# A change to a kernel

A Trainium2 kernel in raw Bass. Each change is traced through the code before it is run; then its result is given, and at the end why.

## The inputs

From the reference program:

~~~python
kernel_name = 'mk_early_fusion_d1_tok_img768_r4_19c204'
~~~

The reference program's inputs, by name, type and shape:

~~~text
x: float32 [16, 3, 96, 96]
txt: float32 [16, 77, 192]
L0_tok_proj_w: float32 [192, 768]
L0_tok_proj_b: float32 [192]
L0_attn_w_qkv: float32 [192, 576]
L0_attn_b_qkv: float32 [576]
L0_attn_scale: float32 [12]
L0_attn_w_proj: float32 [192, 192]
L0_attn_b_proj: float32 [192]
L0_ffn_posembed: float32 [16, 192]
L0_ffn_pos_w: float32 [192, 192]
L0_ffn_pos_b: float32 [192]
L0_ffn_gate_w: float32 [192, 192]
L0_ffn_gate_b: float32 [192]
L0_ffn_eg_w: float32 [16, 96, 192]
L0_ffn_eu_w: float32 [16, 96, 192]
L0_ffn_ed_w: float32 [16, 192, 192]
L0_ffn_sg_w: float32 [192, 384]
L0_ffn_su_w: float32 [192, 384]
L0_ffn_sd_w: float32 [384, 192]
L0_ffn_ln_g: float32 [192]
L0_ffn_ln_b: float32 [192]
L0_ffn_m1_w: float32 [192, 192]
L0_ffn_m1_b: float32 [192]
L0_ffn_m2_w: float32 [192, 192]
L0_ffn_m2_b: float32 [192]
~~~

## The kernel

This version passes the check below. Parts that the changes do not touch are left out, as marked.

~~~python
from contextlib import ExitStack
import concourse.bass as bass
from concourse import mybir
F32 = mybir.dt.float32
BF16 = mybir.dt.bfloat16
U16 = mybir.dt.uint16
ALU = mybir.AluOpType
ACT = mybir.ActivationFunctionType
AX_X = mybir.AxisListType.X
IMAGES, CHANNELS, SIDE, PATCH = 16, 3, 96, 16
PATCHES = (SIDE // PATCH) ** 2
TEXT = 77
TOK = PATCHES + TEXT
# ... lines 14 to 16 left out
D = 192
HALF = D // 2
HEADS, DH = 12, 16
HG = HEADS // 4
EXPERTS = 16
# ... lines 22 to 32 left out
REST = TOKENS - TILES * TILE
# ... lines 34 to 42 left out
MASKED = -1.0e30
EPS1, EPS2 = 1e-5, 1e-6
# ... lines 45 to 50 left out
MISC_B, XG_B, GU_B, Y_B, CODE_B = 0, 3, 4, 5, 6
# ... lines 52 to 63 left out
REST_DOWNS = {OCT * block_no(t, g) + o + DOWN_LAG for t, g, o in REST_SPOTS}
# ... lines 65 to 67 left out
PERIOD = 58
# ... lines 69 to 80 stand in the diff
    return [step for step in range(s2 + 11, s2 + 19) if step % OCT != PREPARE][0:3]
def attention_steps():
    at, used = {}, set(REST_DOWNS)
# ... lines 84 to 87 left out
        for stage in REST_OF if i < AHEAD else STAGES:
# ... lines 89 to 91 left out
                step = max(step, exp_steps(at[i, "s2"])[int(stage[1])] + 1)
# ... lines 93 to 97 left out
ATT_PE = attention_steps()
ORDER = FIRST + sorted(ATT_PE, key=ATT_PE.get)
NTH = {pair: k + 1 for k, pair in enumerate(ORDER)}
# ... lines 101 to 107 left out
        ATT_MORE[_i, f"s{_c}"] = exp_steps(ATT_PE[_i, "s2"])[_c]
PE_STAGE = {step: pair for pair, step in ATT_PE.items()}
OUT_STAGE = {step + 1: pair for pair, step in ATT_PE.items()}
MORE_STAGE = {}
# ... lines 112 to 118 stand in the diff
            assert (block, r // ROUNDS, r % ROUNDS) not in spots
# ... lines 120 to 124 left out
def bank_of(i, stage):
    k = NTH[i, stage] - 1
    return FIRST_BANKS[k % len(FIRST_BANKS)] if k < len(FIRST) else MISC_B
# ... lines 128 to 133 left out
FIRST_GATES = {(0, 3): (2, 0), (0, 7): (2, 1), (1, 1): (3, 0), (1, 3): (3, 1)}
# ... lines 135 to 143 left out
    spots = []
# ... lines 145 to 154 left out
    at = {}
# ... lines 156 to 163 left out
    at = {OCT * n + o: (1,) + pair for (n, o), pair in FIRST_GATES.items()}
# ... lines 165 to 170 left out
    at = {OCT * block_no(t + 1, 1) + o: (t, what) for t in range(1, TILES + 1) for o, what in offsets.items()}
# ... lines 172 to 176 left out
LAST_UNITS = [UNIT_AT[AFTER + spot] for spot in TAIL_SPOTS]
LAST_BANKS = [GU_B, CODE_B, CODE_B + 1, LOOK_B[0]]
FINAL_PE_AT, FINAL_ACT_AT, FINAL_POOL_AT = (final_steps(FINAL_PE, REST_PE), final_steps(FINAL_ACT, REST_ACT),
                                            final_steps(FINAL_POOL, REST_POOL))
UNIT_NTH = {UNIT_AT[step][0:2]: k + 1 for k, step in enumerate(sorted(UNIT_AT))}
FINALS = [FINAL_ACT_AT[step][0] for step in sorted(FINAL_ACT_AT) if FINAL_ACT_AT[step][1] == "y"]
FINAL_NTH = {t: k + 1 for k, t in enumerate(FINALS)}
# ... lines 184 to 199 stand in the diff
                                          [(s, ("final",) + x) for s, x in FINAL_PE_AT.items()])]
# ... lines 201 to 220 left out
def start(t):
# ... lines 222 to 229 stand in the diff
    norm_d = nc.dram_tensor("norm_d", [TOKENS, D], F32, kind="Internal").ap()
    normt_d = nc.dram_tensor("normt_d", [HALF, 2, TOKENS], F32, kind="Internal").ap()
    rest_d = nc.dram_tensor("rest_d", [TILE, D], F32, kind="Internal").ap()
    digit_d = nc.dram_tensor("digit_d", [2, 2, 2, TILE, COLS], BF16, kind="Internal").ap()
    with ExitStack() as ctx:
        def sb(name, shape, dt=F32):
            return ctx.enter_context(nc.sbuf_tensor(name, shape, dt))
        def sem(name):
            return ctx.enter_context(nc.semaphore(name))
        ident = sb("ident", [128, 128])
        wgate = sb("wgate", [HALF + 1, 2, EXPERTS, D])
# ... lines 241 to 244 left out
        gatew = sb("gatew", [HALF + 1, 2, D])
        pe_col = sb("pe_col", [HALF, 2, EXPERTS])
        rows = sb("rows", [128, OCT, COLS], BF16)
# ... lines 248 to 252 left out
        powers = sb("powers", [128, 8])
        ps = ctx.enter_context(nc.psum_tensor("ps", [128, 8, 512], F32))
        wpatch = sb("wpatch", [128, PCH, D])
        bpatch = sb("bpatch", [1, D])
        wqk = sb("wqk", [128, 2, 2 * HG, 128])
        wv = sb("wv", [128, 2, D])
        wo = sb("wo", [128, 2, D])
        maskb = sb("maskb", [TOK, 4, TOK], BF16)
# ... lines 261 to 265 left out
        xn = sb("xn", [TOK, D])
        xt = sb("xt", [128, 2, TOK])
        qt = sb("qt", [128, HG, TOK])
        kz = sb("kz", [128, HG, 4, TOK])
        v = sb("v", [TOK, HEADS, DH + 1])
        score = sb("score", [TOK, HG, 4, TOK])
        probt = sb("probt", [TOK, HEADS, TOK])
        mix = sb("mix", [TOK, HEADS, DH + 1])
        o_s = xn
        ot = sb("ot", [128, 2, TOK])
        h2 = sb("h2", [TOK, D])
# ... lines 277 to 282 stand in the diff
        keys_rest = keys[:, BPT - 1, 0:BANDS]
# ... lines 284 to 314 left out
        st1 = sb("st1", [HALF + 1, 2, TILE])
# ... lines 316 to 322 stand in the diff
        pe_row = early[0:EXPERTS, 960:960 + D]
        pstat = early[0:EXPERTS, 1152:1156]
        codef = early[:, 1156:1156 + 128]
# ... lines 326 to 335 stand in the diff
        zeroed, scaled_q, pe_max, pe_norm, gates_set = (sem("zeroed"), sem("scaled_q"), sem("pe_max"), sem("pe_norm"), sem("gates_set"))
        pe_mm, pe_exp, pe_col_ready, masked, placed_w = sem("pe_mm"), sem("pe_exp"), sem("pe_col_ready"), sem("masked"), sem("placed_w")
        att_done, misc_out, gu_out = sem("att_done"), sem("misc_out"), sem("gu_out")
        att_mean, att_square, att_var, att_rstd, att_norm = (sem("att_mean"), sem("att_square"), sem("att_var"), sem("att_rstd"),
                                                             sem("att_norm"))
        att_max, att_exp, att_rinv, att_o = sem("att_max"), sem("att_exp"), sem("att_rinv"), sem("att_o")
        tok_out, norm_out, normt_out = sem("tok_out"), sem("norm_out"), sem("normt_out")
        nt_gate_in, nt_mlp_in, resid_in, nt_rest_in, rest_out = (sem("nt_gate_in"), sem("nt_mlp_in"), sem("resid_in"),
                                                                 sem("nt_rest_in"), sem("rest_out"))
        packed, gated = sem("packed"), sem("gated")
# ... lines 346 to 358 left out
        shift_ready, yn_ready, y_turned = sem("shift_ready"), sem("yn_ready"), sem("y_turned")
        tanh_ready, half_st1 = sem("tanh_ready"), sem("half_st1")
# ... lines 361 to 367 stand in the diff
            return ps[0:HALF, bank_of(i, stage), 0:256].rearrange("p (k j) -> p k j", k=2)[:, :, 0:TOK]
        def width_of(tm, e):
# ... lines 370 to 375 stand in the diff
            return GU_NTH["gate", t, g, pair]
        with nc.Block() as block:
            @block.sync
            def _(sp):
                def load_image(i):
                    if i >= 2:
                        sp.wait_ge(att_done, NTH[i - 2, "embed"])
                    sp.dma_start(patch[:, i % 2], patches[i]).then_inc(patch_in[i % 2], 16)
# ... lines 384 to 390 stand in the diff
                                     bass.AP(tensor=first.tensor, offset=first.offset,
                                             ap=[list(first.ap[0]), [0, PACK], list(first.ap[1])])).then_inc(rest_out, 16)
                    sp.dma_start(norm_d[at, :], hs[:]).then_inc(norm_out, 16)
# ... lines 394 to 399 stand in the diff
                    sp.dma_start(normt_d[:, :, at], hst[:]).then_inc(normt_out, 16)
# ... lines 401 to 481 left out
                sp.dma_start(wpatch[:], w_patch).then_inc(embed_in, 16)
# ... lines 483 to 491 stand in the diff
                sp.dma_start(codef[32:64], code_in[32:64, 1, :]).then_inc(late_in, 16)
# ... lines 493 to 514 left out
            def _(dve):
# ... lines 516 to 519 left out
                nc.vector.memset(xt[HALF:128, :, :], 1.0).then_inc(zeroed_first, 1)
# ... lines 521 to 561 stand in the diff
                    dve.sem_clear(chains[pair])
                def close_block(n):
                    close_pair(1 if experts_of(n) > 2 else 0)
                    if n == LAST:
                        src = idx[:, n % 2].rearrange("p e r -> p (e r)")
# ... lines 567 to 576 left out
                def slot(t, g):
# ... lines 578 to 580 left out
                    for pair in range(many // 2):
# ... lines 582 to 589 left out
                        for r in range(ROUNDS):
# ... lines 591 to 604 left out
                            if r == 0 and pair:
# ... lines 606 to 614 stand in the diff
                            found.then_inc(ranked, 1)
# ... lines 616 to 664 left out
            def _(act):
# ... lines 666 to 672 stand in the diff
                        nc.scalar.activation(xt[0:HALF], turn_view(i, stage), ACT.Copy).then_inc(misc_out, 1)
                    if stage == "q":
# ... lines 675 to 681 stand in the diff
                        ins.then_inc(misc_out, 1)
# ... lines 683 to 689 stand in the diff
                        c = int(stage[1])
# ... lines 691 to 705 stand in the diff
                            act.wait_ge(normt_out, 16 * i)
                        def to_gate():
                            mine, at = (slice(REST, TOK), 0) if i == 0 else (slice(0, REST + TILE - TOK), TOK - REST)
                            many = mine.stop - mine.start
                            nc.scalar.activation(nt_gate[0:HALF, :, at:at + many], turn_view(i, stage)[:, :, mine],
# ... lines 711 to 717 stand in the diff
                def attend_more(i, stage):
                    if stage in ("embed", "proj"):
                        k = 0 if stage == "embed" else 1
                        act.wait_ge(att_mean, LN[i, stage])
                        if k and i:
                            act.wait_ge(norm_out, 16 * i)
                        if k and i == 1:
                            act.wait_ge(rest_out, 16)
                        nc.scalar.activation((hs if k else xn)[:], h2[:] if k else h[:, i % 2, :], ACT.Square, bias=stat[:, 2 * (i % 2) + k, 1:2],
                                             accum_out=stat[:, 2 * (i % 2) + k, 2:3]).then_inc(att_square, 1)
                    if stage[0] == "s":
                        c = int(stage[1])
                        act.wait_ge(att_max, SCORED[i, stage])
                        for j in range(4):
                            ins = nc.scalar.activation(score[:, c][:, j, :], score[:, c][:, j, :], ACT.Exp,
                                                       bias=nmax[:, 4 * c + j:4 * c + j + 1])
                        ins.then_inc(att_exp, 1)
# ... lines 735 to 853 left out
                def final(t, what):
# ... lines 855 to 878 left out
                    if what == "out":
                        act.wait_ge(m2_done, FINAL_NTH[t])
                        if FINAL_NTH[t] > 1:
                            act.wait_ge(out_done, 16 * (FINAL_NTH[t] - 1))
# ... lines 883 to 911 stand in the diff
                        nc.scalar.activation(codew[:], codef, ACT.Copy).then_inc(placed_w, 1)
# ... lines 913 to 927 left out
                    if (i, stage) == (2, "embed"):
                        keys_out(1, 0, 1)
# ... lines 930 to 937 stand in the diff
# ... lines 938 to 946 left out
# ... lines 947 to 970 stand in the diff
                        pool.wait_ge(att_square, l)
                        nc.gpsimd.tensor_scalar(stat[:, x, 2:3], stat[:, x, 2:3], 1.0 / D, EPS1, ALU.mult, ALU.add).then_inc(att_var, 1)
                        pool.wait_ge(att_var, l)
                        nc.gpsimd.tensor_tensor(stat[:, x, 3:4], stat[:, x, 2:3], powers[0:TOK, 0:1], ALU.pow).then_inc(att_rstd, 1)
                        pool.wait_ge(att_rstd, l)
                        nc.gpsimd.tensor_scalar((hs if k else xn)[:], h2[:] if k else h[:, i % 2, :], stat[:, x, 1:2], stat[:, x, 3:4],
                                                ALU.add, ALU.mult).then_inc(att_norm, 1)
                def hide(tm, u, e):
# ... lines 979 to 987 left out
                    nc.gpsimd.tensor_tensor(turned_s[:, par, :, w], prod_s[:, par, :, w], tanh_s[:, par, :, w],
                                            ALU.mult).then_inc(half_hidden, 1)
# ... lines 990 to 1005 stand in the diff
                    nc.gpsimd.tensor_tensor(dcode[:, 1, 1, w], whole[:, w], dcode[:, 0, 1, w], ALU.subtract).then_inc(parted, 1)
# ... lines 1007 to 1077 left out
                pool.wait_ge(powers_in, 16)
# ... lines 1079 to 1086 stand in the diff
                for step in range(2):
# ... lines 1088 to 1093 stand in the diff
                        pe.wait_ge(misc_out, stage_out(i, stage) - 1)
# ... lines 1095 to 1101 stand in the diff
                        nc.tensor.matmul(whole, ident[0:TOK, 0:TOK], text[:, par, :], start=True, stop=False)
# ... lines 1103 to 1105 left out
                        for ch in range(PCH):
# ... lines 1107 to 1124 stand in the diff
                            for x in range(2):
                                ins = nc.tensor.matmul(ps[:, bank, c * TOK:(c + 1) * TOK], wqk[:, x, first + c, :], xt[:, x, :],
# ... lines 1127 to 1133 stand in the diff
                            ins = nc.tensor.matmul(whole, xt[:, x, :], wv[:, x, :], start=(x == 0), stop=(x == 1))
                        ins.then_inc(att_done, 1)
# ... lines 1136 to 1149 stand in the diff
                    if stage == "mix":
# ... lines 1151 to 1162 left out
                def keep_warm(times, bank):
                    for _ in range(times):
                        nc.tensor.matmul(ps[:, bank, 256:384], ident[:], ident[:], start=True, stop=True)
# ... lines 1166 to 1346 left out
                pe.wait_ge(consts_in, CONSTS)
# ... lines 1348 to 1367 stand in the diff
                        keep_warm(WARM_PACKING, Y_B)
# ... lines 1369 to 1375 left out
                        gate(1, 1, 0)
# ... lines 1377 to 1383 stand in the diff
                put(LAST, OCT // QUADS - 1)
# ... lines 1385 to 1419 left out
    w_qk = halves(w_pad.reshape(D, -1), b_pad.reshape(-1), 128).reshape(128, 2, 2 * HG, 128)
# ... lines 1421 to 1437 left out
        scale=g["L0_attn_scale"], w_v=halves(wqkv[:, 2 * D:], bqkv[2 * D:], 128),
# ... lines 1439 to 1457 left out
~~~

## The check

Each version is built for the chip and then run in the instruction-level simulator with its race detector on. The run must end, and the outputs must be finite and agree with the reference within bounds. A version can fail by a data race, a semaphore race, a deadlock, NaN or inf, wrong values, a read of memory that it has not written, or a refusal by the build. The simulator fills memory that was never written with NaN and refuses most reads of bytes that still belong to an earlier tile.

## Change 1, to the kernel above

~~~diff
--- before.py
+++ after.py
@@ -69,12 +69,13 @@
 AHEAD = 3
 FREE = {None: [0, 2, 4, 6, 8, 10, 12, 14], 0: [1, 5, 7, 9, 11, 13, 15], 1: [1, 5, 7, 13],
         2: [1, 5, 7, 9, 11, 13, 15], 3: [1, 5, 7, 9, 11, 13, 15]}
-FIRST = [(0, "embed"), (0, "turn_x"), (0, "q"), (0, "k"), (0, "v"), (1, "embed"), (0, "s0"), (0, "s1"), (0, "s2"),
-         (1, "turn_x"), (1, "q"), (0, "t0"), (0, "t1"), (0, "t2"), (0, "mix"), (1, "v"), (0, "turn_o"), (0, "proj"), (1, "k"),
-         (0, "turn_h"), (1, "s0"), (1, "s1"), (1, "s2"), (1, "t0"), (1, "t1"), (1, "t2"), (1, "mix"), (1, "turn_o"), (1, "proj"),
-         (1, "turn_h"), (2, "embed"), (2, "turn_x"), (2, "q"), (2, "k"), (2, "v"), (2, "s0"), (2, "s1"), (2, "s2")]
-FIRST_MORE = {(0, "s0"): [(1, "embed")], (0, "s1"): [(0, "s0")], (1, "turn_x"): [(0, "s1"), (0, "s2")], (1, "s1"): [(1, "s0")],
-              (1, "s2"): [(1, "s1"), (1, "s2")]}
+FIRST = [(0, "embed"), (1, "embed"), (0, "turn_x"), (0, "k"), (0, "q"), (0, "s0"), (0, "s1"), (0, "s2"), (0, "v"),
+         (1, "turn_x"), (0, "t0"), (0, "t1"), (1, "q"), (0, "t2"), (0, "mix"), (0, "turn_o"), (0, "proj"), (1, "k"),
+         (0, "turn_h"), (1, "s0"), (1, "s1"), (1, "s2"), (1, "v"), (1, "t0"), (1, "t1"), (1, "t2"), (1, "mix"), (1, "turn_o"),
+         (1, "proj"), (1, "turn_h"), (2, "embed"), (2, "turn_x"), (2, "q"), (2, "k"), (2, "v"), (2, "s0"), (2, "s1"), (2, "s2")]
+EARLY_NORMS = [(0, "embed"), (1, "embed"), (0, "proj")]
+EARLY_COPIES = (1, "turn_x"), (0, "mix")
+OWN_GATES = 6
 REST_OF = STAGES[STAGES.index("t0"):]
 FIRST_BANKS = [2, XG_B, GU_B, CODE_B, CODE_B + 1, 1]
 def exp_steps(s2):
@@ -112,7 +113,7 @@
 for _pair, _step in ATT_MORE.items():
     MORE_STAGE.setdefault(_step, []).append(_pair)
 def max_after():
-    spots = {(0, 0, 0): (1, 1), (0, 0, 1): (1, 2), (1, 0, 9): (2, None)}
+    spots = {(0, 0, 1): (1, 2), (1, 0, 9): (2, None)}
     for i in range(AHEAD, IMAGES):
         for c, step in enumerate(exp_steps(ATT_PE[i, "s2"])):
             block, r = divmod(2 * ROUNDS * (step - 3 - PREPARE) // OCT + 2 * (2 * ROUNDS), 2 * ROUNDS)
@@ -184,16 +185,16 @@
 REST_AT = {step + DOWN_LAG: unit[1] for step, unit in UNIT_AT.items() if unit[0] == 0}
 assert set(REST_AT) <= REST_DOWNS
 BEATS = {9: 2, 11: 1, 14: 3}
-WARM_AHEAD = {(0, "embed"): 5, (0, "turn_x"): 1, (1, "turn_x"): 1, (1, "q"): 2, (0, "mix"): 3, (0, "turn_o"): 2, (0, "proj"): 1,
-              (0, "turn_h"): 1, (1, "s0"): 3, (1, "t0"): 1, (1, "t1"): 1, (1, "t2"): 1, (1, "mix"): 2, (1, "turn_o"): 4,
-              (1, "proj"): 1, (1, "turn_h"): 9, (2, "turn_x"): 1, (2, "s0"): 3}
-WARM_POS, WARM_PACKING, WARM_LAST, WARM_TURN, WARM_UP, WARM_FINAL = 6, 2, 9, 5, 2, (9, 3, 5)
+WARM_AHEAD = {(0, "embed"): 5, (1, "embed"): 2, (0, "turn_x"): 4, (0, "s0"): 3, (0, "mix"): 4, (0, "turn_o"): 4,
+              (0, "proj"): 4, (0, "turn_h"): 2, (1, "s0"): 1, (1, "s1"): 2, (1, "s2"): 3, (1, "t0"): 4, (1, "t1"): 5, (1, "t2"): 6,
+              (1, "mix"): 6, (1, "turn_o"): 6, (1, "proj"): 3, (1, "turn_h"): 12, (2, "turn_x"): 1, (2, "s0"): 3}
+WARM_PACKING, WARM_LAST, WARM_TURN, WARM_UP, WARM_FINAL = 4, 9, 5, 2, (9, 3, 5)
 EARLY_GATES = [(0, 0, 0), (1, 0, 0), (1, 0, 1), (1, 1, 0), (1, 1, 1)]
 GU_USES = [("gate",) + use for use in EARLY_GATES]
 GU_USES += [use for step, use in sorted([(s, ("gate",) + x) for s, x in GATE_AT.items()] +
                                         [(s, ("unit", x[0], x[1])) for s, x in UNIT_AT.items()])]
 GU_NTH = {use: k + 1 for k, use in enumerate(GU_USES)}
-MISC_USES = [("stage",) + pair for pair in FIRST]
+MISC_USES = [("stage",) + pair for pair in FIRST if pair not in EARLY_COPIES]
 MISC_USES += [use for step, use in sorted([(s, ("stage",) + x) for s, x in PE_STAGE.items()] +
                                           [(s, ("turn", n)) for s, n in TURN_AT.items()] +
                                           [(s, ("rest", u)) for s, u in REST_AT.items()] +
@@ -222,8 +223,9 @@
     return 0 if t == 0 else REST + (t - 1) * TILE
 def last_image(t):
     return (REST + TILE * t - 1) // TOK
-LN = {pair: k + 1 for k, pair in enumerate(p for p in ORDER if p[1] in ("embed", "proj"))}
+LN = {pair: k + 1 for k, pair in enumerate(p for p in ORDER if p[1] in ("embed", "proj") and p not in EARLY_NORMS)}
 SCORED = {pair: k + 1 for k, pair in enumerate(p for p in ORDER if p[1] in ("s0", "s1", "s2"))}
+EXPED = {pair: nth - 2 * HG for pair, nth in SCORED.items() if pair[0] >= 2}
 def build(nc, patches, txt, w_patch, b_patch, w_qk, scale, w_v, w_o, pos_t, w_pos, w_gate, b_gate, w_shared,
           w_sdown, w_exp, w_down, w_m1, w_m2, cols, ident_in, place_in, code_in, mask_in, out):
     tok_d = nc.dram_tensor("tok_d", [TOKENS, D], F32, kind="Internal").ap()
@@ -277,6 +279,7 @@
         hs = sb("hs", [TOK, D])
         hst = sb("hst", [HALF, 2, TOK])
         stat = sb("stat", [TOK, 4, 4])
+        bstat = sb("bstat", [TOK, 6])
         nmax = sb("nmax", [TOK, HEADS])
         rinv = sb("rinv", [TOK, HEADS])
         keys = sb("keys", [TILE, BPT, GRP, D])
@@ -316,7 +319,6 @@
         m2s = sb("m2s", [TILE, D])
         fin = m2s
         early = looked_s[:].rearrange("p a c -> p (a c)")
-        mask_f = early[0:TOK, 0:4 * TOK]
         w_pos_s = early[0:HALF + 1, 512:512 + 2 * D].rearrange("p (k d) -> p k d", k=2)
         pos_s = early[0:HALF + 1, 896:896 + 2 * EXPERTS].rearrange("p (k e) -> p k e", k=2)
         scl = early[:, 928:928 + HEADS]
@@ -326,10 +328,11 @@
         placef = early[:, 1284:1284 + 144]
         spare = picked[:].rearrange("p a c -> p (a c)")
         nt_packed = spare[0:HALF + 1, 0:2 * BANDS * TILE].rearrange("p (k b e j) -> p k b e j", k=2, b=BANDS, e=PACK)
-        embed_in, qk_in, v_in, mask_in_s, o_in, pe_in, consts_in = (sem("embed_in"), sem("qk_in"), sem("v_in"), sem("mask_in_s"),
+        embed_in, k_in, q_in, v_in, o_in, pe_in, consts_in = (sem("embed_in"), sem("k_in"), sem("q_in"), sem("v_in"),
                                                                     sem("o_in"), sem("pe_in"), sem("consts_in"))
         late_in, powers_in, gate_tile, pos_in = sem("late_in"), sem("powers_in"), sem("gate_tile"), sem("pos_in")
-        zeroed_first = sem("zeroed_first")
+        zeroed_first, mask_set, rows_set = sem("zeroed_first"), sem("mask_set"), sem("rows_set")
+        early_stat, early_norm, early_kz, early_xt, early_rstd = sem("early_stat"), sem("early_norm"), sem("early_kz"), sem("early_xt"), sem("early_rstd")
         weights_in = sem("even_weights_in"), sem("odd_weights_in")
         patch_in = sem("even_patch_in"), sem("odd_patch_in")
         text_in = sem("even_text_in"), sem("odd_text_in")
@@ -361,7 +364,7 @@
         m1_done, st1_ready, m2_done, fin_ready = sem("m1_done"), sem("st1_ready"), sem("m2_done"), sem("fin_ready")
         out_done, out_last = sem("out_done"), sem("out_last")
         code_low, picked_last, doubled = sem("code_low"), sem("picked_last"), sem("doubled")
-        ZEROED_FIRST, ZEROED, QK_IN, POS_IN, PE_IN, CONSTS, LATE = 8, 6, 32, 32, 32, 16, 16 * 10
+        ZEROED_FIRST, ZEROED, Q_IN, POS_IN, PE_IN, CONSTS, LATE = 8, 5, 32, 32, 32, 16, 16 * 10
         def code_base(n, a):
             return 64 * (n % 2) + LOW_P * a
         def turn_view(i, stage):
@@ -370,6 +373,8 @@
             return TILE if tm else GRP * REST if e == "quarter" else REST
         def expert_load(t, m):
             return 2 * (t - 1) + m // 2
+        def banks_free(k):
+            return sum(pair not in EARLY_COPIES for pair in FIRST[0:k - len(FIRST_BANKS)])
         def stage_out(i, stage):
             return MISC_NTH["stage", i, stage]
         def keys_of(t, g, pair):
@@ -384,7 +389,10 @@
                     sp.dma_start(text[PATCHES:TOK, i % 2, :], txt[i]).then_inc(text_in[i % 2], 16)
                 def store_image(i):
                     at = slice(i * TOK, (i + 1) * TOK)
-                    sp.wait_ge(att_norm, LN[i, "proj"])
+                    if i == 0:
+                        sp.wait_ge(early_norm, len(EARLY_NORMS))
+                    else:
+                        sp.wait_ge(att_norm, LN[i, "proj"])
                     if i == 0:
                         first = hs[0:REST, :]
                         sp.dma_start(rest_d.rearrange("(e p) d -> p e d", e=PACK),
@@ -394,6 +402,7 @@
                     sp.dma_start(tok_d[at, :], h2[:]).then_inc(tok_out, 16)
                     if i == 0:
                         sp.wait_ge(zeroed, ZEROED)
+                        sp.wait_ge(rows_set, 1)
                         build_table(0, 0)
                         build_table(0, 1)
                     sp.wait_ge(misc_out, stage_out(i, "turn_h"))
@@ -483,9 +492,8 @@
                 sp.dma_start(text[PATCHES:TOK, 0, :], txt[0]).then_inc(text_in[0], 16)
                 sp.dma_start(bpatch[:], b_patch).then_inc(embed_in, 16)
                 sp.wait_ge(embed_in, 32)
+                load_image(1)
                 sp.dma_start(wv[:], w_v).then_inc(v_in, 16)
-                sp.dma_start(mask_f, mask_in.rearrange("p h j -> p (h j)")).then_inc(mask_in_s, 16)
-                load_image(1)
                 sp.dma_start(wo[:], w_o).then_inc(o_in, 16)
                 load_image(2)
                 sp.dma_start(codef[0:32], code_in[0:32, 0, :]).then_inc(late_in, 16)
@@ -521,41 +529,90 @@
                 nc.vector.memset(v[:], 1.0).then_inc(zeroed_first, 1)
                 nc.vector.memset(ot[HALF:128, :, :], 1.0).then_inc(zeroed_first, 1)
                 nc.vector.memset(kz[:], 0.0).then_inc(zeroed_first, 1)
+                dve.wait_ge(consts_in, CONSTS)
+                eye = ident[0:TOK, 0:TOK]
+                nc.vector.tensor_scalar(maskb[:], bass.AP(tensor=eye.tensor, offset=eye.offset,
+                                                          ap=[list(eye.ap[0]), [0, 4], list(eye.ap[1])]),
+                                        MASKED, None, ALU.mult).then_inc(mask_set, 1)
+                dve.wait_ge(mask_set, 1)
+                nc.vector.memset(maskb[0:1], 0.0).then_inc(mask_set, 1)
                 nc.vector.memset(nt_packed[HALF:HALF + 1], 1.0).then_inc(zeroed, 1)
                 nc.vector.memset(place[:], 0.0).then_inc(zeroed, 1)
                 nc.vector.memset(nt_gate[HALF:HALF + 1, :, :], 1.0).then_inc(zeroed, 1)
                 nc.vector.memset(st1[HALF:HALF + 1, :, :], 2.0).then_inc(zeroed, 1)
                 nc.vector.memset(table[:], 0.0).then_inc(zeroed, 1)
-                dve.wait_ge(qk_in, QK_IN)
+                def early_layer_norm(i, stage):
+                    x, nth = EARLY_NORMS.index((i, stage)), 3 * EARLY_NORMS.index((i, stage))
+                    src = h2[:] if stage == "proj" else h[:, i % 2, :]
+                    dve.wait_ge(misc_out, stage_out(i, stage))
+                    nc.vector.bn_stats(bstat[:], src).then_inc(early_stat, 1)
+                    dve.wait_ge(early_stat, nth + 1)
+                    nc.vector.bn_aggr(stat[:, x, 0:2], bstat[:]).then_inc(early_stat, 1)
+                    dve.wait_ge(early_stat, nth + 2)
+                    nc.vector.tensor_scalar(stat[:, x, 2:3], stat[:, x, 1:2], EPS1, None, ALU.add).then_inc(early_stat, 1)
+                    dve.wait_ge(early_rstd, x + 1)
+                    nc.vector.tensor_scalar((hs if stage == "proj" else xn)[:], src, stat[:, x, 0:1], stat[:, x, 3:4],
+                                            ALU.subtract, ALU.mult).then_inc(early_norm, 1)
+                def early_keys(i):
+                    dve.wait_ge(att_done, NTH[i, "k"])
+                    for j in range(2, 4):
+                        at = slice(32 * j, 32 * j + 32)
+                        nc.vector.tensor_scalar(kz[at, :, j, :], ps[at, bank_of(i, "k"), 0:HG * TOK].rearrange("p (c j) -> p c j", c=HG),
+                                                1.0, None, ALU.mult).then_inc(early_kz, 1)
+                def score_max(i, only=None):
+                    for c in range(HG) if only is None else [only]:
+                        if i < 2:
+                            dve.wait_ge(att_done, NTH[i, f"s{c}"])
+                            src = ps[0:TOK, bank_of(i, f"s{c}"), 0:4 * TOK].rearrange("p (h j) -> p h j", h=4)
+                        else:
+                            dve.wait_ge(misc_out, stage_out(i, f"s{c}"))
+                            src = score[:, c]
+                        nc.vector.tensor_reduce(nmax[:, 4 * c:4 * c + 4], src, AX_X, ALU.max, negate=True).then_inc(att_max, 1)
+                def set_gates(experts):
+                    for e in experts:
+                        for part in range(2):
+                            nc.vector.tensor_scalar(wgate[0:HALF, part, e, :], gatew[0:HALF, part, :], pe_col[:, part, e:e + 1],
+                                                    None, ALU.mult).then_inc(gates_set, 1)
+                early_layer_norm(0, "embed")
+                dve.wait_ge(pe_mm, 1)
+                nc.vector.tensor_reduce(pstat[:, 0:1], ps[0:EXPERTS, MISC_B, 0:D], AX_X, ALU.max, negate=True).then_inc(pe_max, 1)
+                dve.wait_ge(q_in, Q_IN)
                 nc.vector.tensor_tensor(
                     wqk[:, :, 0:HG, :].rearrange("p k c (h d) -> p k (c h) d", h=4),
                     wqk[:, :, 0:HG, :].rearrange("p k c (h d) -> p k (c h) d", h=4),
                     bass.AP(tensor=scl.tensor, offset=scl.offset,
                             ap=[list(scl.ap[0]), [0, 2], [1, HEADS], [0, 32]]), ALU.mult).then_inc(scaled_q, 1)
-                dve.wait_ge(pe_mm, 1)
-                nc.vector.tensor_reduce(pstat[:, 0:1], ps[0:EXPERTS, MISC_B, 0:D], AX_X, ALU.max, negate=True).then_inc(pe_max, 1)
-                nc.vector.memset(rows[:], 1.0).then_inc(zeroed, 1)
+                early_keys(0)
+                early_layer_norm(1, "embed")
                 dve.wait_ge(pe_exp, 1)
                 nc.vector.reciprocal(pstat[:, 2:3], pstat[:, 1:2]).then_inc(pe_norm, 1)
                 dve.wait_ge(pe_norm, 1)
                 nc.vector.tensor_scalar(pe_row, pe_row, pstat[:, 2:3], None, ALU.mult).then_inc(pe_norm, 1)
-                def score_max(i, only=None):
-                    for c in range(HG) if only is None else [only]:
-                        dve.wait_ge(misc_out, stage_out(i, f"s{c}"))
-                        nc.vector.tensor_reduce(nmax[:, 4 * c:4 * c + 4], score[:, c], AX_X, ALU.max, negate=True).then_inc(att_max, 1)
-                def set_gates(experts):
-                    for e in experts:
-                        for part in range(2):
-                            nc.vector.tensor_scalar(wgate[0:HALF, part, e, :], gatew[0:HALF, part, :], pe_col[:, part, e:e + 1],
-                                                    None, ALU.mult).then_inc(gates_set, 1)
                 score_max(0)
+                dve.wait_ge(att_done, NTH[1, "turn_x"])
+                nc.vector.tensor_scalar(xt[0:HALF], turn_view(1, "turn_x"), 1.0, None, ALU.mult).then_inc(early_xt, 1)
                 dve.wait_ge(pe_in, PE_IN)
                 dve.wait_ge(pe_col_ready, 1)
-                set_gates(range(0, EXPERTS // 2))
-                dve.wait_ge(misc_out, stage_out(0, "mix"))
-                nc.vector.reciprocal(rinv[:], mix[:, :, DH]).then_inc(att_rinv, 1)
-                set_gates(range(EXPERTS // 2, EXPERTS))
-                score_max(1, 0)
+                nc.vector.memset(rows[:], 1.0).then_inc(rows_set, 1)
+                dve.wait_ge(att_done, NTH[0, "mix"])
+                mixed = ps[0:TOK, bank_of(0, "mix"), 0:HEADS * (DH + 1)].rearrange("p (h d) -> p h d", h=HEADS)
+                nc.vector.reciprocal(rinv[:], mixed[:, :, DH]).then_inc(att_rinv, 1)
+                dve.wait_ge(att_rinv, 1)
+                nc.vector.tensor_tensor(o_s[:].rearrange("p (h d) -> p h d", h=HEADS), mixed[:, :, 0:DH],
+                                        bass.AP(tensor=rinv[:].tensor, offset=rinv[:].offset,
+                                                ap=[list(rinv[:].ap[0]), [1, HEADS], [0, DH]]), ALU.mult).then_inc(att_o, 1)
+                set_gates(range(0, OWN_GATES // 2))
+                early_layer_norm(0, "proj")
+                dve.wait_ge(att_done, NTH[0, "turn_h"])
+                for k in range(2):
+                    t_ap, p_ap = turn_view(0, "turn_h")[:, k, 0:REST], pe_col[:, k, :]
+                    nc.vector.tensor_tensor(
+                        nt_packed[0:HALF, k].rearrange("p b e j -> p (b e) j"),
+                        bass.AP(tensor=t_ap.tensor, offset=t_ap.offset, ap=[list(t_ap.ap[0]), [0, EXPERTS], [1, REST]]),
+                        bass.AP(tensor=p_ap.tensor, offset=p_ap.offset, ap=[list(p_ap.ap[0]), [1, EXPERTS], [0, REST]]),
+                        ALU.mult).then_inc(packed, 1)
+                early_keys(1)
+                set_gates(range(OWN_GATES // 2, OWN_GATES))
                 LAST_STEP = 2 * (2 * ROUNDS - 1)
                 def close_pair(pair):
                     dve.wait_ge(chains[pair], LAST_STEP)
@@ -606,9 +663,9 @@
                                 close_pair(0)
                             if r == 0 and pair == 0 and n >= 2:
                                 close_block(n - 1)
-                            if (n, pair, r) == (0, 0, 5):
-                                dve.wait_ge(misc_out, stage_out(1, "mix"))
-                                nc.vector.reciprocal(rinv[:], mix[:, :, DH]).then_inc(att_rinv, 1)
+                            if (n, pair, r) == (0, 0, 0):
+                                score_max(1, 0)
+                                score_max(1, 1)
                             if (n, pair, r) in MAX_AFTER:
                                 score_max(*MAX_AFTER[n, pair, r])
                         if pair == many // 2 - 1:
@@ -666,7 +723,10 @@
                 def attend_out(i, stage):
                     bank = bank_of(i, stage)
                     act.wait_ge(att_done, NTH[i, stage])
-                    if stage == "embed":
+                    if stage in ("embed", "proj") and (i, stage) in EARLY_NORMS:
+                        nc.scalar.activation(h2[:] if stage == "proj" else h[:, i % 2, :], ps[0:TOK, bank, 0:D],
+                                             ACT.Copy).then_inc(misc_out, 1)
+                    elif stage == "embed":
                         nc.scalar.activation(h[:, i % 2, :], ps[0:TOK, bank, 0:D], ACT.Copy,
                                              accum_out=stat[:, 2 * (i % 2), 0:1]).then_inc(misc_out, 1)
                     if stage == "turn_x":
@@ -675,7 +735,7 @@
                         nc.scalar.activation(qt[:], ps[:, bank, 0:HG * TOK].rearrange("p (c j) -> p c j", c=HG),
                                              ACT.Copy).then_inc(misc_out, 1)
                     if stage == "k":
-                        for j in range(4):
+                        for j in range(2 if i < 2 else 4):
                             at = slice(32 * j, 32 * j + 32)
                             ins = nc.scalar.activation(kz[at, :, j, :], ps[at, bank, 0:HG * TOK].rearrange("p (c j) -> p c j", c=HG),
                                                        ACT.Copy)
@@ -683,7 +743,14 @@
                     if stage == "v":
                         nc.scalar.activation(v[:, :, 0:DH], ps[0:TOK, bank, 0:D].rearrange("p (h d) -> p h d", h=HEADS),
                                              ACT.Copy).then_inc(misc_out, 1)
-                    if stage[0] == "s":
+                    if stage[0] == "s" and i < 2:
+                        c = int(stage[1])
+                        act.wait_ge(att_max, SCORED[i, stage])
+                        for j in range(4):
+                            ins = nc.scalar.activation(score[:, c][:, j, :], ps[0:TOK, bank, j * TOK:(j + 1) * TOK], ACT.Exp,
+                                                       bias=nmax[:, 4 * c + j:4 * c + j + 1])
+                        ins.then_inc(misc_out, 1)
+                    elif stage[0] == "s":
                         nc.scalar.activation(score[:, int(stage[1])], ps[0:TOK, bank, 0:4 * TOK].rearrange("p (h j) -> p h j", h=4),
                                              ACT.Copy).then_inc(misc_out, 1)
                     if stage in ("t0", "t1", "t2"):
@@ -691,15 +758,13 @@
                         nc.scalar.activation(probt[:, 4 * c:4 * c + 4, :], ps[0:TOK, bank, 0:4 * TOK].rearrange("p (h j) -> p h j", h=4),
                                              ACT.Copy).then_inc(misc_out, 1)
                     if stage == "mix":
-                        if i:
-                            act.wait_ge(att_o, i)
+                        act.wait_ge(att_o, i)
                         nc.scalar.activation(mix[:].rearrange("p h d -> p (h d)"), ps[0:TOK, bank, 0:HEADS * (DH + 1)],
                                              ACT.Copy).then_inc(misc_out, 1)
                     if stage == "turn_o":
                         nc.scalar.activation(ot[0:HALF], turn_view(i, stage), ACT.Copy).then_inc(misc_out, 1)
-                    if stage == "proj":
-                        if i:
-                            act.wait_ge(tok_out, 16 * i)
+                    if stage == "proj" and i:
+                        act.wait_ge(tok_out, 16 * i)
                         nc.scalar.activation(h2[:], ps[0:TOK, bank, 0:D], ACT.Copy, accum_out=stat[:, 2 * (i % 2) + 1, 0:1]).then_inc(misc_out, 1)
                     if stage == "turn_h":
                         if i:
@@ -711,7 +776,7 @@
                                                  ACT.Copy).then_inc(gate_tile, 1)
                         if i == 1:
                             to_gate()
-                            act.wait_ge(packed, 2)
+                        act.wait_ge(packed, 2)
                         nc.scalar.activation(hst[:], turn_view(i, stage), ACT.Copy).then_inc(misc_out, 1)
                         if i == 0:
                             to_gate()
@@ -883,29 +948,28 @@
                         nc.scalar.activation(m2s[:], ps[:, MISC_B, 0:D], ACT.Copy, scale=0.5).then_inc(misc_out, 1)
                 act.dma_start(ident[:], ident_in).then_inc(consts_in, 16)
                 act.wait_ge(embed_in, 32)
-                act.dma_start(wqk[:], w_qk).then_inc(qk_in, 16)
-                act.dma_start(scl, bass.AP(tensor=scale.tensor, offset=0, ap=[[0, 128], [1, HEADS]])).then_inc(qk_in, 16)
+                act.dma_start(wqk[:, :, HG:2 * HG, :], w_qk[:, :, HG:2 * HG, :]).then_inc(k_in, 16)
+                act.dma_start(scl, bass.AP(tensor=scale.tensor, offset=0, ap=[[0, 128], [1, HEADS]])).then_inc(q_in, 16)
+                act.dma_start(wqk[:, :, 0:HG, :], w_qk[:, :, 0:HG, :]).then_inc(q_in, 16)
                 act.wait_ge(zeroed_first, ZEROED_FIRST)
                 nc.scalar.activation(nmax[0:1, 0:1], ones[0:1, 0:1], ACT.Copy)
                 for i, stage in FIRST:
-                    attend_out(i, stage)
-                    if stage in ("embed", "proj") and (i, stage) != (1, "embed"):
+                    if (i, stage) not in EARLY_COPIES:
+                        attend_out(i, stage)
+                    if stage in ("embed", "proj") and (i, stage) not in EARLY_NORMS:
                         attend_more(i, stage)
                     if (i, stage) == (0, "embed"):
                         act.wait_ge(consts_in, CONSTS)
                         nc.scalar.activation(identb[:], ident[:], ACT.Copy).then_inc(masked, 1)
-                    if (i, stage) == (0, "turn_x"):
-                        act.wait_ge(mask_in_s, 16)
-                        nc.scalar.activation(maskb[:].rearrange("p h j -> p (h j)"), mask_f, ACT.Copy).then_inc(masked, 1)
-                    if (i, stage) == (0, "k"):
+                    if (i, stage) == (0, "q"):
                         act.wait_ge(pe_max, 1)
                         nc.scalar.activation(pe_row, ps[0:EXPERTS, MISC_B, 0:D], ACT.Exp, bias=pstat[:, 0:1],
                                              accum_out=pstat[:, 1:2]).then_inc(pe_exp, 1)
-                    if (i, stage) == (0, "s2"):
+                    if (i, stage) == (0, "s0"):
                         act.wait_ge(pe_mm, 2)
                         nc.scalar.activation(pe_col[:], ps[0:HALF, MISC_B, 256:256 + 2 * EXPERTS].rearrange("p (c e) -> p c e", c=2),
                                              ACT.Copy).then_inc(pe_col_ready, 1)
-                    if (i, stage) == (1, "s0"):
+                    if (i, stage) == (0, "turn_h"):
                         keys_out(0, 0, 0)
                     if (i, stage) == (1, "mix"):
                         act.wait_ge(late_in, LATE)
@@ -930,8 +994,6 @@
                         keys_out(1, 1, 0)
                     if (i, stage) == (2, "turn_x"):
                         keys_out(1, 1, 1)
-                    for more in FIRST_MORE.get((i, stage), ()):
-                        attend_more(*more)
                 code_out(0, 0)
                 code_out(0, 1)
                 slots(slot)
@@ -947,24 +1009,28 @@
             @block.gpsimd
             def _(pool):
                 def attend(i, stage):
+                    if (i, stage) in EARLY_NORMS:
+                        x = EARLY_NORMS.index((i, stage))
+                        pool.wait_ge(early_stat, 3 * x + 3)
+                        nc.gpsimd.tensor_tensor(stat[:, x, 3:4], stat[:, x, 2:3], powers[0:TOK, 0:1], ALU.pow).then_inc(early_rstd, 1)
+                        return
                     if stage in ("embed", "proj"):
                         k = 0 if stage == "embed" else 1
                         x = 2 * (i % 2) + k
                         pool.wait_ge(misc_out, stage_out(i, stage))
                         nc.gpsimd.tensor_scalar(stat[:, x, 1:2], stat[:, x, 0:1], -1.0 / D, 0.0, ALU.mult, ALU.add).then_inc(att_mean, 1)
-                    if stage == "mix":
+                    if stage == "mix" and i:
                         pool.wait_ge(misc_out, stage_out(i, stage))
-                        if i >= 2:
-                            minus = powers[0:TOK, 4:5]
-                            nc.gpsimd.tensor_tensor(rinv[:], mix[:, :, DH], bass.AP(tensor=minus.tensor, offset=minus.offset,
-                                                                                    ap=[list(minus.ap[0]), [0, HEADS]]),
-                                                    ALU.pow).then_inc(att_rinv, 1)
+                        minus = powers[0:TOK, 4:5]
+                        nc.gpsimd.tensor_tensor(rinv[:], mix[:, :, DH], bass.AP(tensor=minus.tensor, offset=minus.offset,
+                                                                                ap=[list(minus.ap[0]), [0, HEADS]]),
+                                                ALU.pow).then_inc(att_rinv, 1)
                         pool.wait_ge(att_rinv, i + 1)
                         nc.gpsimd.tensor_tensor(o_s[:].rearrange("p (h d) -> p h d", h=HEADS), mix[:, :, 0:DH],
                                                 bass.AP(tensor=rinv[:].tensor, offset=rinv[:].offset,
                                                         ap=[list(rinv[:].ap[0]), [1, HEADS], [0, DH]]), ALU.mult).then_inc(att_o, 1)
                 def attend_more(i, stage):
-                    if stage in ("embed", "proj"):
+                    if stage in ("embed", "proj") and (i, stage) not in EARLY_NORMS:
                         k = 0 if stage == "embed" else 1
                         x = 2 * (i % 2) + k
                         l = LN[i, stage]
@@ -990,16 +1056,6 @@
                     pool.wait_ge(half_hidden, 2 * before + 2)
                     nc.gpsimd.tensor_tensor(hid[:, par, :, w], prod_s[:, par, :, w], turned_s[:, par, :, w],
                                             ALU.add).then_inc(hidden, 1)
-                def pack():
-                    pool.wait_ge(misc_out, stage_out(0, "turn_h"))
-                    pool.wait_ge(pe_col_ready, 1)
-                    for k in range(2):
-                        t_ap, p_ap = hst[:, k, 0:REST], pe_col[:, k, :]
-                        nc.gpsimd.tensor_tensor(
-                            nt_packed[0:HALF, k].rearrange("p b e j -> p (b e) j"),
-                            bass.AP(tensor=t_ap.tensor, offset=t_ap.offset, ap=[list(t_ap.ap[0]), [0, EXPERTS], [1, REST]]),
-                            bass.AP(tensor=p_ap.tensor, offset=p_ap.offset, ap=[list(p_ap.ap[0]), [1, EXPERTS], [0, REST]]),
-                            ALU.mult).then_inc(packed, 1)
                 def square(n):
                     pool.wait_ge(plain, n + 1)
                     w = slice(0, experts_of(n) * TOP)
@@ -1079,8 +1135,13 @@
                 for i, stage in FIRST:
                     attend(i, stage)
                     attend_more(i, stage)
-                    if (i, stage) == (0, "turn_h"):
-                        pack()
+                    if (i, stage) == (1, "embed"):
+                        pool.wait_ge(pe_in, PE_IN)
+                        pool.wait_ge(pe_col_ready, 1)
+                        for e in range(OWN_GATES, EXPERTS):
+                            for part in range(2):
+                                nc.gpsimd.tensor_scalar(wgate[0:HALF, part, e, :], gatew[0:HALF, part, :], pe_col[:, part, e:e + 1],
+                                                        0.0, ALU.mult, ALU.add).then_inc(gates_set, 1)
                 square(0)
                 slots(slot)
                 hide(*UNIT_AT[AFTER - 1][0:3])
@@ -1088,6 +1149,11 @@
                     final(TILES, step)
             @block.tensor
             def _(pe):
+                def wait_xt(i):
+                    if (i, "turn_x") in EARLY_COPIES:
+                        pe.wait_ge(early_xt, 1)
+                    else:
+                        pe.wait_ge(misc_out, stage_out(i, "turn_x"))
                 def attend(i, stage):
                     k, par, bank = NTH[i, stage], i % 2, bank_of(i, stage)
                     if k > len(FIRST):
@@ -1095,7 +1161,7 @@
                         if k == len(FIRST) + 1:
                             pe.wait_ge(gu_out, len(EARLY_GATES))
                     elif k > len(FIRST_BANKS):
-                        pe.wait_ge(misc_out, k - len(FIRST_BANKS))
+                        pe.wait_ge(misc_out, banks_free(k))
                     whole = ps[0:TOK, bank, 0:D]
                     if stage == "embed":
                         pe.wait_ge(text_in[par], 16 * (i // 2) + 16)
@@ -1107,18 +1173,23 @@
                             nc.tensor.matmul(ps[0:PATCHES, bank, 0:D], patch[:, par, ch, :], wpatch[:, ch, :], start=False, stop=False)
                         nc.tensor.matmul(whole, ones[0:1, 0:TOK], bpatch[:], start=False, stop=True).then_inc(att_done, 1)
                     if stage in ("turn_x", "turn_h", "turn_o"):
+                        made = (i, "proj" if stage == "turn_h" else "embed")
                         if stage == "turn_o":
                             pe.wait_ge(att_o, i + 1)
+                        elif made in EARLY_NORMS:
+                            pe.wait_ge(early_norm, EARLY_NORMS.index(made) + 1)
                         else:
-                            pe.wait_ge(att_norm, LN[i, "embed" if stage == "turn_x" else "proj"])
+                            pe.wait_ge(att_norm, LN[made])
                         src = {"turn_x": xn, "turn_h": hs, "turn_o": o_s}[stage]
                         for c in range(2):
                             ins = nc.tensor.transpose(ps[0:HALF, bank, 128 * c:128 * c + TOK], src[:, HALF * c:HALF * (c + 1)],
                                                       ident[0:TOK, 0:TOK])
                         ins.then_inc(att_done, 1)
                     if stage in ("q", "k"):
-                        pe.wait_ge(misc_out, stage_out(i, "turn_x"))
-                        if (i, stage) == (0, "q"):
+                        wait_xt(i)
+                        if i == 0 and stage == "k":
+                            pe.wait_ge(k_in, 16)
+                        if i == 0 and stage == "q":
                             pe.wait_ge(scaled_q, 1)
                         first = 0 if stage == "q" else HG
                         for c in range(HG):
@@ -1127,7 +1198,7 @@
                                                        start=(x == 0), stop=(x == 1))
                         ins.then_inc(att_done, 1)
                     if stage == "v":
-                        pe.wait_ge(misc_out, stage_out(i, "turn_x"))
+                        wait_xt(i)
                         if i == 0:
                             pe.wait_ge(v_in, 16)
                         for x in range(2):
@@ -1136,14 +1207,20 @@
                     if stage[0] == "s":
                         c = int(stage[1])
                         if i == 0:
-                            pe.wait_ge(masked, 2)
+                            pe.wait_ge(masked, 1)
+                            pe.wait_ge(mask_set, 2)
                         nc.tensor.matmul(ps[0:TOK, bank, 0:4 * TOK], identb[0:TOK, 0:TOK], maskb[:], start=True, stop=False)
-                        pe.wait_ge(misc_out, stage_out(i, "k"))
+                        pe.wait_ge(misc_out, max(stage_out(i, "q"), stage_out(i, "k")))
+                        if i < 2:
+                            pe.wait_ge(early_kz, 2 * i + 2)
                         nc.tensor.matmul(ps[0:TOK, bank, 0:4 * TOK], qt[:, c, :], kz[:, c, :, :], start=False,
                                          stop=True).then_inc(att_done, 1)
                     if stage in ("t0", "t1", "t2"):
                         c = int(stage[1])
-                        pe.wait_ge(att_exp, SCORED[i, f"s{c}"])
+                        if i < 2:
+                            pe.wait_ge(misc_out, stage_out(i, f"s{c}"))
+                        else:
+                            pe.wait_ge(att_exp, EXPED[i, f"s{c}"])
                         for j in range(4):
                             ins = nc.tensor.transpose(ps[0:TOK, bank, j * TOK:(j + 1) * TOK], score[:, c][:, j, :], ident[0:TOK, 0:TOK])
                         ins.then_inc(att_done, 1)
@@ -1348,20 +1425,19 @@
                 for i, stage in FIRST:
                     keep_warm(WARM_AHEAD.get((i, stage), 0), Y_B)
                     attend(i, stage)
-                    if (i, stage) == (0, "embed"):
-                        keep_warm(WARM_POS, Y_B)
+                    if (i, stage) == (0, "turn_x"):
                         pe.wait_ge(pos_in, POS_IN)
                         for k in range(2):
                             ins = nc.tensor.matmul(ps[0:EXPERTS, MISC_B, 0:D], pos_s[0:HALF + k, k, :], w_pos_s[0:HALF + k, k, :],
                                                    start=(k == 0), stop=(k == 1))
                         ins.then_inc(pe_mm, 1)
-                    if (i, stage) == (0, "s0"):
+                    if (i, stage) == (0, "s1"):
                         pe.wait_ge(pe_norm, 2)
                         for k in range(2):
                             ins = nc.tensor.transpose(ps[0:HALF, MISC_B, 256 + EXPERTS * k:256 + EXPERTS * (k + 1)],
                                                       pe_row[:, HALF * k:HALF * (k + 1)], ident[0:EXPERTS, 0:EXPERTS])
                         ins.then_inc(pe_mm, 1)
-                    if (i, stage) == (1, "s0"):
+                    if (i, stage) == (0, "turn_h"):
                         pe.wait_ge(pe_col_ready, 1)
                         pe.wait_ge(pe_in, PE_IN)
                         pe.wait_ge(zeroed, 1)
@@ -1377,7 +1453,7 @@
                     if (i, stage) == (2, "turn_x"):
                         gate(1, 1, 1)
                 pe.wait_ge(placed_w, 5 + PER // 2)
-                pe.wait_ge(misc_out, len(FIRST))
+                pe.wait_ge(misc_out, len(FIRST) - len(EARLY_COPIES))
                 make_code(0, 0)
                 make_code(0, 1)
                 slots(slot)
~~~

### Trace

1. Hunks, in order.
 - FIRST is reordered, FIRST_MORE is dropped, and EARLY_NORMS, EARLY_COPIES and OWN_GATES are added.
 - `max_after` loses spot (0,0,0).
 - The WARM tables change. MISC_USES skips the two early copies, LN skips the early norms, and EXPED is new.
 - Buffers and semaphores: `bstat` [TOK,6], no `mask_f`, `k_in`/`q_in`, `mask_set`, `rows_set`, the `early_*` semaphores; ZEROED goes from 6 to 5.
 - SP: store_image waits and load order.
 - DVE: mask building, three layer norms, half of the key copies, maxima from PSUM, the xt copy, the image-0 mix division, packing, and 6 experts' gates.
 - ACT: less copying; exp straight from PSUM.
 - Pool: pow for the early norms, gates 6 to 15, no `pack`.
 - PE: waits and the positions of the side matmuls.

2. New order numbers: (0,embed)1, (1,embed)2, (0,turn_x)3, (0,k)4, (0,q)5, (0,s0..s2)6-8, (0,v)9, (1,turn_x)10, t0 11, t1 12, (1,q)13, t2 14, mix 15, turn_o 16, proj 17, (1,k)18, turn_h 19, (1,s0..s2)20-22, (1,v)23, (1,t0)24. The list still has 38 entries and the same set. Banks cycle 2,3,4,6,7,1. `misc_out` numbers drop by one after 10 and by two after 15: (0,v)=9, t0=10, (1,q)=12, t2=13, turn_o=14, proj=15, (1,k)=16, turn_h=17, (1,s0)=18.

3. Is a bank rewritten before a DVE reader is done? `banks_free(k)` counts ACT copies only.
 - Bank 6: (0,k) at 4 is also read by `early_keys(0)`. The rewrite is at 10, and PE passed `pe.wait_ge(early_kz, 2 * i + 2)` at 6.
 - Bank 6 again: (1,turn_x) at 10 is copied by DVE. The rewrite is at 16, after `wait_xt(1)` at 13 waited `early_xt`.
 - Bank 4: mix at 15 is read by the division. turn_o at 16 waits `att_o` 1, before (1,s1) at 21.
 - Bank 1: (1,k) at 18 is rewritten at 24, after `early_kz` 4 at 20.
 - Bank 2: turn_h at 19 is read by the packing before `act.wait_ge(packed, 2)`, so `misc_out` 17 covers it. `to_gate` reads after that increment, but (1,t0) at 24 waits `misc_out` 18, a later ACT instruction on its FIFO queue, before 25 rewrites bank 2.
 - Score banks: DVE reads first, ACT waits `att_max`, then increments `misc_out`.

4. Do ACT and DVE collide in the key bank? ACT copies j=0,1 (partitions 0-63) and DVE j=2,3 (64-127), possibly at the same moment. The Trainium skill's PSUM page states that different quadrants of one bank may be accessed together and measured that clean. These are disjoint quadrants, and the `kz` destinations are disjoint too.

5. Deadlock at the start.
 - DVE: norm 0 (`misc_out` 1, Pool's pow), then `pe_mm` 1, which PE gives after turn_x with `early_norm` 1. Then `scaled_q`, which releases (0,q), then `early_keys(0)` at `att_done` 4, then norm 1.
 - ACT: after q it waits `pe_max`, which DVE gave before scaling, then raises `pe_exp`.
 - DVE: `pe_norm` 2, then the maxima.
 - ACT after s0 waits `pe_mm` 2. PE gives it after s1, which needs only `misc_out` 5 and `pe_norm` 2. No cycle.
 - Pool after (1,embed) blocks on `pe_col_ready`, which ACT raises after s0. Pool is not needed again until the norm of (0,proj).

6. Deadlock later. DVE packing waits `att_done` 19. ACT's turn_h waits `packed`. `keys_out(0, 0, 0)` precedes (1,s0) on ACT, so ACT does not need `att_max` 4 before giving block 0 its keys. DVE's `score_max(1, 0)` and `(1, 1)` then wait 20 and 21, for which PE needs `early_kz` 4, raised before block 0. s2 follows at (0,0,1) with `att_done` 22. The `att_max` order 4,5,6 matches SCORED, and (2) at (1,0,9) gives 7-9.

7. Does gate(0,0,0), moved before (1,s0), land in a FIRST bank? Its bank line is left out. `if k == len(FIRST) + 1: pe.wait_ge(gu_out, len(EARLY_GATES))` guards the first MISC_B stage, which points to bank 0, outside FIRST_BANKS. Earlier bank-0 readers end at `pe_col_ready`, which PE waits there.

8. Layer norms. `early_stat` rises by 3 per norm, and waits of nth+1, nth+2 and 3x+3 match. stat slots 0,1,2 are rewritten by (2,embed), (2,proj) and (3,embed) much later; (1,proj) uses slot 3. `bstat` is reused only after DVE waited out `bn_aggr`. D=192 gives one 6-value `bn_stats`, and `bn_aggr` leaves mean and variance, used with subtract and mult. LN now starts with (1,proj)=1, and only non-early pairs raise `att_mean`, `att_square` and `att_norm`.

9. SBUF hazards.
 - xn: norm 1 writes after `att_done` 4, past turn_x at 3. The division writes o_s (which is xn) after 15, past 10.
 - xt: the DVE copy waits 10, past (0,v) at 9.
 - kz: image 1 writes after 18, past s2 at 8. The same-engine memset is ordered through ACT's `zeroed_first` wait and PE's chain.
 - mix and rinv: image 1's ACT copy waits `att_o` 1, and Pool's rinv write follows that copy.
 - hs and h2: store_image(0) waits `early_norm` 3, and image 1 waits `norm_out`, `rest_out` and `tok_out`.
 - nmax: image 1's maxima follow 20, after PE waited for the exps at t0..t2.

10. Counters. The remaining `zeroed` memsets are nt_packed, place, nt_gate, st1 and table: 5, nt_packed still first for `zeroed` 1. SP waits `rows_set`, raised by the `rows` memset, ahead of build_table. `q_in` gets 32 from two DMAs and `k_in` 16. `att_exp` is now raised only for i>=2, and EXPED subtracts 2*HG=6, so (2,s0)=1.

11. `gates_set` gets 12 increments from DVE and 20 from Pool, 32 in all. Its waits are left out. A wait for all 32 is sound; a partial wait could be met by either engine. The printed lines do not decide.

12. Mask: DVE waits `consts_in`, writes MASKED times identity over 4 heads, waits `mask_set` 1, then zeroes row 0; PE waits 2. Whether the host mask equals this is in omitted lines. The new DVE operands have at most one PSUM tensor input, Pool touches only SBUF, and the matmul operands are unchanged.

13. No fault follows from the printed lines. The riskiest access is DVE reading FIRST banks outside `misc_out`; `pe.wait_ge(early_kz, 2 * i + 2)`, `wait_xt` and `att_o` close it. What remains open is the unseen `gates_set` waits and the mask's equality. The forecast is a pass.

Verdict before the run: it passes the check (chance of passing: 75 in 100).

### Result

The version passed the check.

## Why change 1 passed

A near version failed with a data race:

~~~text
PsumBankConflict: PSUM bank conflict (core 0): Activation READ(ps) and the earlier DVE READ(ps) both use PSUM bank 2, partitions 0-31, and nothing orders them: the earlier instruction is DVE instruction #16 and engine Activation is only synchronized with DVE instructions through #8.
Prior Instruction I-1570 : DVE BNStats wait:S[att_done]>=1 out=[dt.float32@bstat_set:[[6, 113], [1, 6]]] in=[dt.float32@ps_set+1024:[[4096, 113], [1, 192]]]  update:S[early_stat]++1
Current Instruction I-15427 : ACT Activation wait:S[att_done]>=1 out=[dt.float32@h_set:[[384, 113], [1, 192]]] in=[dt.float32@ps_set+1024:[[4096, 113], [1, 192]], 0, 1, 0] func=ActivationFunctionType.Copy  update:S[misc_out]++1
~~~

From that version to this one (the hunks that bear on the fault; 6 others are left out):

~~~diff
--- before.py
+++ after.py
@@ -75,5 +75,5 @@
          (1, "proj"), (1, "turn_h"), (2, "embed"), (2, "turn_x"), (2, "q"), (2, "k"), (2, "v"), (2, "s0"), (2, "s1"), (2, "s2")]
 EARLY_NORMS = [(0, "embed"), (1, "embed"), (0, "proj")]
-EARLY_COPY = (1, "turn_x")
+EARLY_COPIES = (1, "turn_x"), (0, "mix")
 OWN_GATES = 6
 REST_OF = STAGES[STAGES.index("t0"):]
@@ -544,6 +544,6 @@
                 def early_layer_norm(i, stage):
                     x, nth = EARLY_NORMS.index((i, stage)), 3 * EARLY_NORMS.index((i, stage))
-                    src = ps[0:TOK, bank_of(i, stage), 0:D]
-                    dve.wait_ge(att_done, NTH[i, stage])
+                    src = h2[:] if stage == "proj" else h[:, i % 2, :]
+                    dve.wait_ge(misc_out, stage_out(i, stage))
                     nc.vector.bn_stats(bstat[:], src).then_inc(early_stat, 1)
                     dve.wait_ge(early_stat, nth + 1)
@@ -778,5 +777,5 @@
                         if i == 1:
                             to_gate()
-                            act.wait_ge(packed, 2)
+                        act.wait_ge(packed, 2)
                         nc.scalar.activation(hst[:], turn_view(i, stage), ACT.Copy).then_inc(misc_out, 1)
                         if i == 0:
@@ -956,5 +955,5 @@
                 nc.scalar.activation(nmax[0:1, 0:1], ones[0:1, 0:1], ACT.Copy)
                 for i, stage in FIRST:
-                    if (i, stage) != EARLY_COPY:
+                    if (i, stage) not in EARLY_COPIES:
                         attend_out(i, stage)
                     if stage in ("embed", "proj") and (i, stage) not in EARLY_NORMS:
~~~

The easiest place to break is a PSUM bank that both ACT and DVE read after one `att_done` value. The Trainium skill's PSUM page states the rule: two engines on one bank and quadrant collide, reads against reads included. The message applies it.

In the near version `early_layer_norm` took `src = ps[0:TOK, bank_of(i, stage), 0:D]` after `dve.wait_ge(att_done, NTH[i, stage])`. ACT's copy into `h` waits on the same semaphore. The message names BNStats I-1570 and Activation I-15427, both on `att_done` >= 1 and both at element offset 1024. At 512 words a bank that is bank 2, where (0, "embed") stands.

This version takes `src = h2[:] if stage == "proj" else h[:, i % 2, :]` after `dve.wait_ge(misc_out, stage_out(i, stage))`, so DVE reads SBUF once the copy has finished.

Two other edits remove likely pairs that the message does not name. `EARLY_COPIES` now holds (0, "mix"), so only DVE reads that bank. `act.wait_ge(packed, 2)` now also applies to image 0, so ACT reads (0, "turn_h") after DVE's packing. For scores ACT waits on `att_max`. In the key bank the two engines use different quadrants, 0-63 and 64-127.

On a chip. No chip run of this version is shown, and a pass in the simulator leaves that open.

The trace in hindsight. The forecast was right. Steps 3 and 4 decided it: they close turn_h with `packed`, the scores with `att_max` and the key bank by quadrants. The trace never tests the two-reader hazard for the layer norm; step 5 mentions its `misc_out` 1 only for deadlock, and step 13's riskiest list omits it.

Step 5 is false in "which needs only `misc_out` 5 and `pe_norm` 2": before its second matmul s1 also waits `early_kz` 2, `masked` 1 and `mask_set` 2. DVE raises `early_kz` before norm 1, so there is still no cycle.

Step 7 rested on left-out lines: the gates' bank was inferred. The pass settles the doubts about `gates_set` (12 + 20 = 32) and the mask for this check.

To carry over. To that end: when work on a matmul result is moved to a second engine, check every stage where both engines read that PSUM bank and quadrant: a shared wait on the producer does not order the two reads, so let one wait on the other, read the SBUF copy, be dropped, or split the work so that the two engines use different quadrants, as in the key bank here.
